# A change to a kernel

A Trainium2 kernel in Tile for eight cores. Each change is traced through the code before it is run; then its result is given, and at the end why.

## The inputs

From the reference program:

~~~python
kernel_name = 'mk_seq_postln_d1_jaxref_r4_3f31a7'
_drawn_inputs = setup_float32
def setup_float32(seed: int=0):
    np.random.seed(seed)
    _w = jnp.asarray
    def _L0_attn_setup():
        import math
        import jax, jax.numpy as jnp
        import numpy as np
        NUM_HEADS = 32
        HIDDEN = 1024
        HEAD_DIM = HIDDEN // NUM_HEADS
        NEG_INF = -1e+30
        def _alibi_slopes(n: int) -> jnp.ndarray:
            cp2 = 2 ** math.floor(math.log2(n))
            base = 2.0 ** (-2.0 ** (-(math.log2(cp2) - 3)))
            slopes = base ** np.arange(1, cp2 + 1, dtype=np.float64)
            if cp2 != n:
                extra_base = 2.0 ** (-2.0 ** (-(math.log2(2 * cp2) - 3)))
                rem = min(cp2, n - cp2)
                extra = extra_base ** np.arange(1, 1 + 2 * rem, 2, dtype=np.float64)
                slopes = np.concatenate([slopes, extra])
            return jnp.asarray(slopes, dtype=jnp.float32)
        key = jax.random.key(0)
        k1, k2, k3 = jax.random.split(key, 3)
        B, S = (2, 512)
        hidden_states = jax.random.normal(k1, (B, S, HIDDEN), dtype=jnp.float32)
        Wqkv = jax.random.normal(k2, (HIDDEN, NUM_HEADS * HEAD_DIM + 2 * HEAD_DIM), dtype=jnp.float32) * 0.02
        Wo = jax.random.normal(k3, (HIDDEN, HIDDEN), dtype=jnp.float32) * 0.02
        return {'hidden_states': hidden_states, 'Wqkv': Wqkv, 'Wo': Wo}
    _L0_attn_in = _L0_attn_setup()
    def _L0_ffn_setup():
        import jax, jax.numpy as jnp
        import numpy as np
        GROUP_SIZE = 128
        QMAX = 7.0
        QMIN = -8.0
        def quantize_dequantize(w):
            out_f, in_f = w.shape
            wg = w.reshape(out_f, in_f // GROUP_SIZE, GROUP_SIZE)
            absmax = jnp.max(jnp.abs(wg), axis=-1, keepdims=True)
            scale = absmax / QMAX
            safe_scale = jnp.where(scale > 0, scale, 1.0)
            q = jnp.clip(jnp.round(wg / safe_scale), QMIN, QMAX)
            wq = q * scale
            return wq.reshape(out_f, in_f)
        key = jax.random.key(0)
        k1, k2, k3 = jax.random.split(key, 3)
        B, S, D_IN, D_OUT = (4, 512, 1024, 1024)
        x = jax.random.normal(k1, (B, S, D_IN), dtype=jnp.float32)
        weight = jax.random.normal(k2, (D_OUT, D_IN), dtype=jnp.float32) * 0.02
        bias = jax.random.normal(k3, (D_OUT,), dtype=jnp.float32) * 0.02
        return {'x': x, 'weight': weight, 'bias': bias}
    _L0_ffn_in = _L0_ffn_setup()
    _d = {'L0_attn_hidden_states': _L0_attn_in['hidden_states'], 'L0_attn_Wqkv': _L0_attn_in['Wqkv'], 'L0_attn_Wo': _L0_attn_in['Wo'], 'L0_ffn_weight': _L0_ffn_in['weight'], 'L0_ffn_bias': _L0_ffn_in['bias']}
    _x0 = _d['L0_attn_hidden_states']
    _d['L0_attn_hidden_states'] = jax.random.normal(jax.random.fold_in(jax.random.key(0), 1), (4, 1024, 1024), dtype=_x0.dtype)
    del _x0
    return _d
def setup_float32(seed=0):
    import zlib
    import numpy as np
    out = dict(_drawn_inputs(seed))
    spreads = {}
    factors = {'L0_ffn_bias': 3.407}
    for name, (base, spread) in spreads.items():
        noise = np.random.default_rng([zlib.crc32(name.encode()), seed]).standard_normal(out[name].shape)
        drawn = base * np.exp(spread * noise) if base else spread * noise
        out[name] = jnp.asarray(drawn.astype(out[name].dtype))
    for name, factor in factors.items():
        out[name] = (out[name] * factor).astype(out[name].dtype)
    return out
def setup_inputs():
    return {k: jnp.asarray(v).astype(jnp.bfloat16) for k, v in setup_float32(0).items()}
~~~

## The kernel

This version passes the check below. Parts that the changes do not touch are left out, as marked.

~~~python
import math
import ml_dtypes
import numpy as np
import concourse.bass as bass
from concourse import mybir
from concourse.libnrt import PhysicalAddress, get_dma_mask_from_physical, logical_to_physical_core_id
AF = mybir.ActivationFunctionType
ALU = mybir.AluOpType
AX = mybir.AxisListType
ET = mybir.EngineType
BF = mybir.dt.bfloat16
F32 = mybir.dt.float32
I32 = mybir.dt.int32
H = 1024
NHEAD = 32
D = 32
EPS = 1e-5
MAGIC = 12582912.0
ARRIVAL = (0, 1, 3, 5, 4, 7, 2, 6)
NAUG = 3
# ... lines 21 to 23 left out
    base = 2.0 ** (-(2.0 ** (-(math.log2(NHEAD) - 3))))
# ... lines 25 to 27 left out
    for _ in range(n):
# ... lines 29 to 49 left out
    am = np.zeros((4, 5, NAUG, 512), bf)
# ... lines 51 to 54 left out
        am[r, 0, g], am[r, 1, g] = hi, lo
# ... lines 56 to 75 left out
def _exact(tc, ins, out, dist_d, id_d):
    nc = tc.nc
    x, wqkv, wo = ins["L0_attn_hidden_states"], ins["L0_attn_Wqkv"], ins["L0_attn_Wo"]
    wf, bias = ins["L0_ffn_weight"], ins["L0_ffn_bias"]
# ... lines 80 to 85 left out
    ):
        ident = wp.tile([128, 128], BF, name="x_id")
        nc.sync.dma_start(out=ident[:], in_=id_d[:, :])
        wq = wp.tile([128, 8, H + 64], BF, name="x_wq")
        nc.sync.dma_start(out=wq[:], in_=wqkv[:, :].rearrange("(t p) n -> p t n", p=128))
        wos = wp.tile([128, 8, H], BF, name="x_wo")
        nc.sync.dma_start(out=wos[:], in_=wo[:, :].rearrange("(t p) n -> p t n", p=128))
        bb = wp.tile([128, H], BF, name="x_bb")
# ... lines 94 to 98 left out
        epst = wp.tile([128, 1], F32, name="x_eps")
        nc.vector.memset(epst[:], EPS)
        wall = wp.tile([128, 8, H], BF, name="x_wall")
        wk4 = wp.tile([128, 8, 4, 32], BF, name="x_wk4")
        nc.vector.tensor_copy(wk4[:], wq[:, :, None, H:H + 32].broadcast_to([128, 8, 4, 32]))
        def transpose8(dst, src):
            tp = pg.tile([128, 8, 128], BF, name="x_tp", tag="g")
# ... lines 106 to 124 left out
        xT = wp.tile([128, 8, H], BF, name="x_xT")
# ... lines 126 to 128 left out
        def norm(r):
            bs = wk.tile([128, 2, 6], F32, name="x_bs")
            for hh in range(2):
                nc.vector.bn_stats(bs[:, hh, :], r[:, 512 * hh:512 * hh + 512])
            ag = wk.tile([128, 2], F32, name="x_ag")
# ... lines 134 to 138 left out
        with tc.For_i(0, 4, 1) as b:
# ... lines 140 to 153 left out
            with tc.For_i(0, 1024, 128) as q0:
# ... lines 155 to 167 left out
                at = wk.tile([128, H], BF, name="x_at")
                for h in range(NHEAD):
                    g, r = divmod(h, 4)
                    sl = slice(32 * r, 32 * r + 32)
                    sp = ps.tile([128, 2, 512], F32, name="x_s")
# ... lines 173 to 189 left out
                aT = wk.tile([128, 8, 128], BF, name="x_aT")
                transpose8(aT[:], at)
                r = wk.tile([128, H], F32, name="x_r")
                for hh in range(2):
                    rp = pg.tile([128, 512], F32, name="x_rp", tag="g")
# ... lines 195 to 201 left out
                for hh in range(2):
                    up = pg.tile([128, 512], F32, name="x_up", tag="g")
# ... lines 204 to 211 left out
def kernel(tc, ins, outs):
# ... lines 213 to 228 left out
    pid = nc.sync.partition_id()
# ... lines 230 to 235 left out
    ):
# ... lines 237 to 239 left out
        wq = wp.tile([128, 8, H], BF, name="wq")
        wos = wp.tile([128, 8, H], BF, name="wos")
        ident = wp.tile([128, 128], BF, name="ident")
        ptab = wp.tile([128, 256], BF, name="ptab")
        am = wp.tile([128, NAUG, 512], BF, name="am")
        eh = wp.tile([128, 8, NHEAD - 4 * NAUG], F32, name="eh")
        vh = wp.tile([128, 8, NHEAD - 4 * NAUG, 33], BF, name="vh")
        sel = wp.tile([128, 8], F32, name="sel")
        wsh = wk.tile([128, 8, 128], BF, name="wsh", tag="rq")
        bb = wp.tile([128, H], BF, name="bb")
# ... lines 250 to 262 left out
        ones = wp.tile([128, 1], BF, name="ones")
        nc.vector.memset(ones[:], 1.0 / H)
        epst = wp.tile([128, 1], F32, name="epst")
# ... lines 266 to 278 left out
        rcs = wp.tile([128, 4, NHEAD], F32, name="rcs")
# ... lines 280 to 286 left out
        vv = wp.tile([128, 8, 32], BF, name="vv")
        krv = wk.tile([128, 8, 64], BF, name="krv", tag="rT")
        wall = wp.tile([128, 8, 8, 128], BF, name="wall")
        every = [wp.tile([128, 8, H], BF, name=f"every{j}") for j in range(4)]
        fin = xo
        xT = wp.tile([128, 8, 512], BF, name="xT")
        kt = wp.tile([128, 8, 128], BF, name="kt")
        va = wp.tile([128, 8, 33], BF, name="va")
        qt = [wp.tile([128, 512], BF, name=f"qt{g}") for g in range(8)]
        NP = 3
        pt = [wp.tile([128, 4, H], BF, name=f"pt{i}") for i in range(NP)]
# ... lines 298 to 300 left out
        with tc.collective(replica_groups=[list(range(8))], shared_outs=[krv[:], vv[:], wall[:], flags[:]] + [e[:] for e in every], sems=22) as cc, tc.manual_schedule(engines={ET.PE, ET.DVE, ET.Activation}):
            k_sem, w_sem, v_sem = cc.sems[0], cc.sems[1], cc.sems[6]
# ... lines 303 to 320 left out
            for j in range(4):
                tp = psg.tile([128, 8, 128], BF, name="tp", tag="gen")
# ... lines 323 to 344 left out
            for arm in tc.SwitchCoreId([ET.Pool], n=128):
                dst = PhysicalAddress.from_phys(logical_to_physical_core_id(arm.logical ^ 1))
                mask = get_dma_mask_from_physical(arm.pa.phys, dst.phys)
                n = bin(get_dma_mask_from_physical(dst.phys, arm.pa.phys)).count("1")
                cc.remote_dma(krv[:], kto[:], remote_sem=k_sem, pid=dst.pnc, routing_id=dst.rid, dma_engine_mask=mask)
                cc.remote_dma(vv[64:128], vv[0:64], remote_sem=v_sem, pid=dst.pnc, routing_id=dst.rid, dma_engine_mask=mask)
                cc.wait_inc(k_sem, n, acquire=[krv[:]])
                cc.wait_inc(v_sem, n, acquire=[vv[64:128]])
# ... lines 353 to 361 left out
            def qproj(g, c0, c1):
                st = {}
                def piece(t0, t1):
                    if t0 == 0:
                        st["qp"] = psg.tile([128, c1 - c0], F32, name="qp", tag="gen")
                    for t in range(t0, t1):
                        nc.tensor.matmul(st["qp"][:], wq[:, t, 128 * g:128 * g + 128], xT[:, t, c0:c1], start=(t == 0), stop=(t == 7))
                    if t1 == 8:
                        nc.vector.tensor_copy(qt[g][:, c0:c1], st["qp"][:])
                return lambda: piece(0, 4), lambda: piece(4, 8)
            def vheads(g):
                h0 = 4 * (g - NAUG)
                nc.gpsimd.tensor_tensor(out=vh[:, :, h0:h0 + 4, :], in0=va[:, :, None, :].broadcast_to([128, 8, 4, 33]), in1=eh[:, :, h0:h0 + 4, None].broadcast_to([128, 8, 4, 33]), op=ALU.mult)
            def wprep():
# ... lines 376 to 381 left out
                wc = wk.tile([128, 8, 128], BF, name="wc", tag="aT")
                wT = wk.tile([128, H], BF, name="wT", tag="rT")
                nc.vector.tensor_reduce(out=amx[:], in_=wsh[:], axis=AX.X, op=ALU.max, apply_absolute_value=True)
                nc.vector.tensor_scalar(out=scl[:], in0=amx[:], scalar1=1.0 / 7.0, scalar2=None, op0=ALU.mult)
                nc.vector.tensor_scalar(out=saf[:], in0=scl[:], scalar1=0.0, scalar2=None, op0=ALU.is_le)
                nc.vector.tensor_tensor(out=saf[:], in0=saf[:], in1=scl[:], op=ALU.add)
                nc.vector.reciprocal(saf[:], saf[:])
                def scales():
                    nc.gpsimd.tensor_tensor(out=wf32[:], in0=wsh[:], in1=saf[:, :, None].broadcast_to([128, 8, 128]), op=ALU.mult)
                def rounds():
                    nc.vector.tensor_scalar(out=wf32[:], in0=wf32[:], scalar1=MAGIC, scalar2=MAGIC, op0=ALU.add, op1=ALU.subtract)
                def clips():
                    nc.vector.tensor_scalar(out=wf32[:], in0=wf32[:], scalar1=7.0, scalar2=-8.0, op0=ALU.min, op1=ALU.max)
                    nc.gpsimd.tensor_tensor(out=wf32[:], in0=wf32[:], in1=scl[:, :, None].broadcast_to([128, 8, 128]), op=ALU.mult)
                    nc.gpsimd.tensor_tensor(out=idw[:], in0=ident[:, None, :].broadcast_to([128, 8, 128]), in1=sel[:, :, None].broadcast_to([128, 8, 128]), op=ALU.mult)
                def sums(h):
                    nc.vector.tensor_reduce(out=ws[:, h:h + 1], in_=wf32[:, 4 * h:4 * h + 4, :], axis=AX.XY, op=ALU.add)
                    if h:
                        nc.vector.tensor_scalar(out=ws[:, 0:1], in0=ws[:, 0:1], scalar1=ws[:, 1:2], scalar2=1.0, op0=ALU.add, op1=ALU.add)
                        nc.vector.tensor_scalar(out=ws[:, 0:1], in0=ws[:, 0:1], scalar1=-1.0 / H, scalar2=None, op0=ALU.mult)
                def centre(h):
                    sl = slice(4 * h, 4 * h + 4)
                    nc.vector.scalar_tensor_tensor(out=wc[:, sl, :], in0=wf32[:, sl, :], scalar=ws[:, 0:1], in1=idw[:, sl, :], op0=ALU.add, op1=ALU.add)
                def share():
                    wtp = psg.tile([128, 8, 128], BF, name="wtp", tag="gen")
                    for t in range(8):
                        nc.tensor.transpose(wtp[:, t, :], wc[:, t, :], ident[:])
                    nc.vector.tensor_copy(wT[:], wtp[:].rearrange("p a b -> p (a b)"))
                    inc = cc.remote_dma_broadcast_einops(wall[:].rearrange("p r i o -> p r (i o)"), wT[:], remote_sem=w_sem, repeat="R p f -> S p R f")
                    cc.wait_inc(w_sem, inc, acquire=[wall[:]])
                return scales, rounds, clips, lambda: sums(0), lambda: sums(1), lambda: centre(0), lambda: centre(1), share
            npt = [0]
            def attention(j, g, at):
                P = pt[npt[0] % NP]
                npt[0] += 1
                blocks = [(2 * j + 1, 64, 64)] + [(kb, 0, 128) for kb in range(2 * j, -1, -1)]
                units, cur, width = [], [], 0
                for b in blocks:
                    if width + b[2] > 512:
                        units.append(cur)
                        cur, width = [], 0
                    cur.append(b)
                    width += b[2]
                units.append(cur)
                def scores(u, col):
                    n = sum(b[2] for b in u)
                    sp = [pss.tile([128, 2, 512], F32, name="sp", tag="s") for _ in range(2)]
                    o = 0
                    for bi, (kb, c0, w) in enumerate(u):
                        c = 128 * j + c0
                        for r in range(4):
                            nc.tensor.matmul(sp[r // 2][:, r % 2, o:o + w], kt[32 * r:32 * r + 32, kb, :], qt[g][32 * r:32 * r + 32, c:c + w], start=(bi == 0), stop=(g >= NAUG), skip_group_check=True)
                        if g < NAUG:
                            for r in range(4):
                                nc.tensor.matmul(sp[r // 2][:, r % 2, o:o + w], ptab[32 * r:32 * r + 5, 128:256], am[32 * r:32 * r + 5, g, c - 64 * kb:c - 64 * kb + w], start=False, stop=True, skip_group_check=True)
                        o += w
                    for a in range(2):
                        nc.scalar.activation(P[:, 2 * a:2 * a + 2, col:col + n], sp[a][:, :, 0:n], AF.Exp)
                nb = len(blocks)
# ... lines 441 to 448 stand in the diff
                            mv = va[:, kb, :] if g < NAUG else vh[:, kb, 4 * (g - NAUG) + r, :]
                            nc.tensor.matmul(pv[:, r, :], P[:, r, 128 * bi:128 * bi + 128], mv, start=(r == 0 and bi == 0), stop=(bi == nb - 1), skip_group_check=True)
                    if b1 == nb:
# ... lines 452 to 457 stand in the diff
                for u in units:
                    steps.append((lambda u=u, col=col: scores(u, col), mask if b0 == 0 else None, lambda b0=b0, b1=b0 + len(u): pvs(b0, b1)))
# ... lines 460 to 499 stand in the diff
                    tp = psg.tile([128, 8, 128], BF, name="atp", tag="gen")
                    for t in range(8):
                        nc.tensor.transpose(tp[:, t, :], at[:, t, :], ident[:])
                    st["aT"] = wk.tile([128, 8, 128], BF, name="aT")
                    nc.vector.tensor_copy(st["aT"][:], tp[:])
                    st["rT"] = wk.tile([128, 8, 128], BF, name="rT")
                    st["rq"] = wk.tile([128, 8, 128], BF, name="rq")
                def wo_b(ho):
                    if ho % 4 == 0:
                        st["rp"] = psg.tile([128, 4, 128], F32, name="rp", tag="gen")
                    rp = st["rp"]
                    for t in range(8):
                        nc.tensor.matmul(rp[:, ho % 4, :], wos[:, t, 128 * ho:128 * ho + 128], st["aT"][:, t, :], start=(t == 0), stop=(t == 7), skip_group_check=True)
                    if ho % 4 == 3:
                        sl = slice(ho - 3, ho + 1)
# ... lines 515 to 531 stand in the diff
                        rstd = wk.tile([128, 1], F32, name="rstd")
                        rsqrt(rstd[:], v[:, 1:2])
                        e.tensor_tensor(out=v[:, 2:3], in0=v[:, 1:2], in1=rstd[:], op=ALU.mult)
                    e.tensor_scalar(out=v[:, 3:4], in0=v[:, 0:1], scalar1=-EPS, scalar2=EPS * EPS, op0=ALU.mult, op1=ALU.add)
                    st["v"] = v
                    st["u"] = wk.tile([128, 2, 512], F32, name="u")
                    st["bs"] = wk.tile([128, 2, 6], F32, name="bs")
# ... lines 539 to 545 stand in the diff
                    if q % 4 == 3:
                        nc.vector.scalar_tensor_tensor(out=st["u"][:, hh, :], in0=bb[:, 512 * hh:512 * hh + 512], scalar=st["v"][:, 2:3], in1=up[:], op0=ALU.mult, op1=ALU.add)
                        later.append(lambda: nc.vector.bn_stats(st["bs"][:, hh, :], st["u"][:, hh, :]))
                def ln():
# ... lines 550 to 557 stand in the diff
                        e.tensor_tensor(out=w[:, 0:1], in0=ag[:, 1:2], in1=st["v"][:, 3:4], op=ALU.add)
                        rsqrt(w[:, 1:2], w[:, 0:1])
                    e.tensor_scalar(out=w[:, 2:3], in0=ag[:, 0:1], scalar1=-1.0, scalar2=w[:, 1:2], op0=ALU.mult, op1=ALU.mult)
                    st["w"] = w
                def norm():
# ... lines 563 to 595 stand in the diff
                e.tensor_scalar(out=c[:, 2, :], in0=f, scalar1=1e34, scalar2=None, op0=ALU.is_le)
                e.tensor_tensor(out=c[:, 0, :], in0=c[:, 0, :], in1=c[:, 1, :], op=ALU.mult)
                cb = wk.tile([128, 128], BF, name="cb", bufs=1)
                e.tensor_tensor(out=cb[:], in0=c[:, 0, :], in1=c[:, 2, :], op=ALU.mult)
                return cb
            def gather(cb):
                cp = psg.tile([128, 1], F32, name="cp", tag="gen")
                nc.tensor.matmul(cp[:], cb[:], one[:], start=True, stop=True)
                nc.scalar.activation(mine[:, 0:1], cp[:], AF.Identity, bias=c128[:, 0:1], scale=-1.0)
                inc = cc.remote_dma_broadcast_einops(flags[:], mine[:], remote_sem=cc.sems[14], repeat="R p f -> S p R f")
                cc.wait_inc(cc.sems[14], inc, acquire=[flags[:]])
            def verdict():
                fs = wk.tile([128, 1], BF, name="fs", bufs=1)
                with nc.allow_low_precision("counts"):
                    nc.vector.tensor_reduce(out=fs[:], in_=flags[:], axis=AX.XY, op=ALU.max)
                fp = psg.tile([1, 1], F32, name="fp", tag="gen")
                nc.tensor.matmul(fp[:], fs[:], one[:], start=True, stop=True)
# ... lines 613 to 707 stand in the diff
            fill[2] += [lambda: vheads(4)]
            fill[5] += [lambda: vheads(5)]
            fill[7] += [lambda: vheads(6)]
            fill[9] += [lambda: vheads(7)]
            after = dict(zip((1, 4, 5, 8, 9, 10, 11, 14), wprep_))
            def back(v):
                if n[0] == 0:
                    v[1]()
                if pend and pend[0][1] is not None:
                    pend[0][1]()
                slot()
                v[2]()
                while later:
                    later.pop(0)()
                n[0] += 1
                if n[0] in after:
                    after[n[0]]()
                if v[3] is not None:
                    v[3]()
            def queue(fs):
                for q, f in enumerate(fs):
                    if q < len(fill):
# ... lines 730 to 736 stand in the diff
                    s_()
                    if (j, g, si) == (3, 0, 1):
                        for f in qproj(0, 0, 384):
                            f()
                    if (j, g, si) == (3, 0, 0):
# ... lines 742 to 784 stand in the diff
~~~

## The check

Each version is built for the chip and then run in the instruction-level simulator with its race detector on. The run must end, and the outputs must be finite and agree with the reference within bounds. A version can fail by a data race, a semaphore race, a deadlock, NaN or inf, wrong values, a read of memory that it has not written, or a refusal by the build. The simulator fills memory that was never written with NaN and refuses most reads of bytes that still belong to an earlier tile. Tile gives a tile its slot at its first write; tiles of one tag take their slots in the order in which the code first writes them, while other ready work may be reordered; a deadlock over slots is found when the kernel is built.

## Change 1, to the kernel above

~~~diff
--- before.py
+++ after.py
@@ -441,8 +441,8 @@
                 st = {}
                 def pvs(b0, b1):
                     if b0 == 0:
-                        st["pv"] = psg.tile([128, 4, 33], F32, name="pv", tag="gen")
-                    pv = st["pv"]
+                        st["t"] = psg.tile([128, 272], F32, name="pv", tag="gen")
+                    pv = st["t"][:, 0:132].rearrange("p (r d) -> p r d", r=4)
                     for r in range(4):
                         for bi in range(b0, b1):
                             kb = blocks[bi][0]
@@ -452,6 +452,8 @@
                         rc = rcs[:, j, 4 * g:4 * g + 4].rearrange("p (r o) -> p r o", o=1)
                         nc.vector.reciprocal(rc, pv[:, :, 32:33])
                         nc.vector.tensor_tensor(out=at[:, g, :].rearrange("p (r d) -> p r d", r=4), in0=pv[:, :, 0:32], in1=rc.broadcast_to([128, 4, 32]), op=ALU.mult)
+                        while hooks:
+                            hooks.pop(0)(st["t"][:, 264:266])
                 def mask():
                     nc.vector.tensor_tensor(out=P[:, :, 64:192], in0=P[:, :, 64:192], in1=ptab[:, None, 0:128].broadcast_to([128, 4, 128]), op=ALU.mult)
                 steps, col, b0 = [], 64, 0
@@ -460,40 +462,71 @@
                     col += sum(b[2] for b in u)
                     b0 += len(u)
                 return steps, P
-            def attention0(p, at):
+            def attention20(g, at):
                 P = pt[npt[0] % NP]
                 npt[0] += 1
-                blocks = [(1, 64, 64), (0, 0, 128)]
-                Pv = P[:].rearrange("p h (s c) -> p h s c", c=512)
-                def scores():
+                if g < NP:
+                    nc.gpsimd.memset(P[:, :, 256:320], 0.0)
+                Pv = P[:].rearrange("p h (s c) -> p h s c", c=256)
+                st = {}
+                def pieces(blocks):
                     sp = [pss.tile([128, 2, 512], F32, name="sp", tag="s") for _ in range(2)]
-                    for k in range(2):
-                        g, o = 2 * p + k, 192 * k
-                        for kb, c, w in blocks:
+                    o = 0
+                    for j, kb, c0, w in blocks:
+                        c = 128 * j + c0
+                        for r in range(4):
+                            nc.tensor.matmul(sp[r // 2][:, r % 2, o:o + w], kt[32 * r:32 * r + 32, kb, :], qt[g][32 * r:32 * r + 32, c:c + w], start=(o == 0), stop=(g >= NAUG), skip_group_check=True)
+                        if g < NAUG:
                             for r in range(4):
-                                nc.tensor.matmul(sp[r // 2][:, r % 2, o:o + w], kt[32 * r:32 * r + 32, kb, :], qt[g][32 * r:32 * r + 32, c:c + w], start=(o == 0), stop=(g >= NAUG), skip_group_check=True)
-                            if g < NAUG:
-                                for r in range(4):
-                                    nc.tensor.matmul(sp[r // 2][:, r % 2, o:o + w], ptab[32 * r:32 * r + 5, 128:256], am[32 * r:32 * r + 5, g, c - 64 * kb:c - 64 * kb + w], start=False, stop=True, skip_group_check=True)
-                            o += w
+                                nc.tensor.matmul(sp[r // 2][:, r % 2, o:o + w], ptab[32 * r:32 * r + 5, 128:256], am[32 * r:32 * r + 5, g, c - 64 * kb:c - 64 * kb + w], start=False, stop=True, skip_group_check=True)
+                        o += w
+                    return sp
+                def scores1():
+                    sp = pieces([(0, 1, 64, 64), (0, 0, 0, 128), (2, 5, 64, 64), (2, 4, 0, 128)])
                     for a in range(2):
-                        nc.scalar.activation(Pv[:, 2 * a:2 * a + 2, :, 64:256], sp[a][:, :, 0:384].rearrange("p h (s c) -> p h s c", c=192), AF.Exp)
+                        nc.scalar.activation(Pv[:, 2 * a:2 * a + 2, 0:2, 64:256], sp[a][:, :, 0:384].rearrange("p h (s c) -> p h s c", c=192), AF.Exp)
+                def scores2():
+                    sp = pieces([(2, kb, 0, 128) for kb in (3, 2, 1, 0)])
+                    for a in range(2):
+                        nc.scalar.activation(P[:, 2 * a:2 * a + 2, 512:1024], sp[a][:], AF.Exp)
                 def mask():
-                    for k in range(2):
-                        (nc.vector if p == 1 else nc.gpsimd).tensor_tensor(out=Pv[:, :, k, 64:192], in0=Pv[:, :, k, 64:192], in1=ptab[:, None, 0:128].broadcast_to([128, 4, 128]), op=ALU.mult)
-                def pvs():
-                    pv = psg.tile([128, 8, 33], F32, name="pv0", tag="gen")
-                    for k in range(2):
-                        g = 2 * p + k
+                    nc.vector.tensor_tensor(out=Pv[:, :, 0:2, 64:192], in0=Pv[:, :, 0:2, 64:192], in1=ptab[:, None, None, 0:128].broadcast_to([128, 4, 2, 128]), op=ALU.mult)
+                def pvs(bs):
+                    if bs[0][0] == 0:
+                        st["t"] = psg.tile([128, 272], F32, name="pv0", tag="gen")
+                    pv = st["t"][:, 0:264].rearrange("p (c r d) -> p c r d", c=2, r=4)
+                    for n_, (ci, kb, col) in enumerate(bs):
                         for r in range(4):
-                            for bi in range(2):
-                                kb = blocks[bi][0]
-                                mv = va[:, kb, :] if g < NAUG else vh[:, kb, 4 * (g - NAUG) + r, :]
-                                nc.tensor.matmul(pv[:, 4 * k + r, :], Pv[:, r, k, 128 * bi:128 * bi + 128], mv, start=(k == 0 and r == 0 and bi == 0), stop=(bi == 1), skip_group_check=True)
-                    rc = rcs[:, 0, 8 * p:8 * p + 8].rearrange("p (r o) -> p r o", o=1)
-                    nc.vector.reciprocal(rc, pv[:, :, 32:33])
-                    nc.vector.tensor_tensor(out=at[:, 2 * p:2 * p + 2, :].rearrange("p g (r d) -> p (g r) d", r=4), in0=pv[:, :, 0:32], in1=rc.broadcast_to([128, 8, 32]), op=ALU.mult)
-                return [(scores, mask, pvs)], P
+                            mv = va[:, kb, :] if g < NAUG else vh[:, kb, 4 * (g - NAUG) + r, :]
+                            nc.tensor.matmul(pv[:, ci, r, :], P[:, r, col:col + 128], mv, start=(col == 0 and r == 0), stop=(kb == 0), skip_group_check=True)
+                    if bs[-1][2] == 896:
+                        rc = rcs[:, 0:3:2, 4 * g:4 * g + 4]
+                        nc.vector.reciprocal(rc.rearrange("p c (r o) -> p c r o", o=1), pv[:, :, :, 32:33])
+                        nc.vector.tensor_tensor(out=at[:, :, g, :].rearrange("p c (r d) -> p c r d", r=4), in0=pv[:, :, :, 0:32], in1=rc.rearrange("p c (r o) -> p c r o", o=1).broadcast_to([128, 2, 4, 32]), op=ALU.mult)
+                        while hooks:
+                            hooks.pop(0)(st["t"][:, 264:266])
+                return [
+                    (scores1, mask, lambda: pvs([(0, 1, 0), (0, 0, 128), (1, 5, 256), (1, 4, 384)])),
+                    (scores2, None, lambda: pvs([(1, 3, 512), (1, 2, 640), (1, 1, 768), (1, 0, 896)])),
+                ], P
+            hooks = []
+            def store(j):
+                base = {0: 6, 1: 14}.get(j)
+                for arm in tc.SwitchCoreId([ET.Pool, ET.SP], n=128):
+                    r = arm.logical % 8
+                    if r != 0:
+                        dst = PhysicalAddress.from_phys(logical_to_physical_core_id(arm.logical - r))
+                        mask = get_dma_mask_from_physical(arm.pa.phys, dst.phys)
+                        cc.remote_dma(every[j][:, r, :], fin[j][:], remote_sem=cc.sems[2 + j] if base is None else cc.sems[base + r], pid=dst.pnc, routing_id=dst.rid, dma_engine_mask=mask)
+                    else:
+                        n = [bin(get_dma_mask_from_physical(logical_to_physical_core_id(arm.logical + d), arm.pa.phys)).count("1") for d in range(8)]
+                        for s in range(8) if base is None else ARRIVAL:
+                            if s and base is not None:
+                                cc.wait_inc(cc.sems[base + s], n[s], acquire=[every[j][:, s, :]])
+                            elif s == 1:
+                                cc.wait_inc(cc.sems[2 + j], sum(n[1:]), acquire=[every[j][:]])
+                            ov = out[s // 2].rearrange("(c two) h -> c two h", two=2)
+                            nc.sync.dma_start(out=ov[128 * j:128 * j + 128, s % 2, :], in_=fin[j][:] if s == 0 else every[j][:, s, :])
             def post(j, at):
                 st = {}
                 def tr():
@@ -515,17 +548,21 @@
                         nc.vector.tensor_tensor(out=st["rT"][:, sl, :], in0=rp[:], in1=xT[:, sl, 128 * j:128 * j + 128], op=ALU.add)
                         eng = nc.gpsimd if ho == 3 else nc.vector
                         eng.tensor_tensor(out=st["rq"][:, sl, :], in0=st["rT"][:, sl, :], in1=st["rT"][:, sl, :], op=ALU.mult)
-                def stats():
-                    sp_ = psg.tile([128, 2], F32, name="stp", tag="gen")
+                def stats(sp_=None):
+                    if sp_ is None:
+                        if j > 1:
+                            hooks.append(stats)
+                            return
+                        sp_ = pss.tile([128, 2], F32, name="stp", tag="s")[:]
                     for k, src in enumerate((st["rT"], st["rq"])):
                         for t in range(8):
-                            nc.tensor.matmul(sp_[:, k:k + 1], src[:, t, :], ones[:], start=(k == 0 and t == 0), stop=(t == 7), skip_group_check=True)
+                            nc.tensor.matmul(sp_[:, k:k + 1], src[:, t, :], ones[:], start=(j < 2 and k == 0 and t == 0), stop=(t == 7), skip_group_check=True)
                     mv = wk.tile([128, 2], F32, name="mv")
-                    nc.vector.tensor_copy(mv[:], sp_[:])
+                    nc.vector.tensor_copy(mv[:], sp_)
                     v = wk.tile([128, 4], F32, name="vv")
-                    e = nc.vector if j == 1 else nc.gpsimd
+                    e = nc.vector if j < 2 else nc.gpsimd
                     e.tensor_scalar(out=v[:, 0:1], in0=mv[:, 0:1], scalar1=mv[:, 0:1], scalar2=mv[:, 1:2], op0=ALU.mult, op1=ALU.subtract)
-                    if j == 1:
+                    if j < 2:
                         nc.scalar.activation(v[:, 2:3], v[:, 0:1], AF.Sqrt, bias=epst[:, 0:1], scale=-1.0)
                     else:
                         e.tensor_scalar(out=v[:, 1:2], in0=v[:, 0:1], scalar1=-1.0, scalar2=EPS, op0=ALU.mult, op1=ALU.add)
@@ -539,7 +576,7 @@
                 def ffn_q(q):
                     hh = q // 4
                     if q % 4 == 0:
-                        st["up"] = psg.tile([128, 512], F32, name="up", tag="gen")
+                        st["up"] = psg.tile([128, 512], F32, name="up", tag="gen") if j > 1 else pss.tile([128, 512], F32, name="up", tag="s")
                     up = st["up"]
                     for t in range(2 * (q % 4), 2 * (q % 4) + 2):
                         nc.tensor.matmul(up[:], st["rT"][:, t, :], wall[:, 4 * hh:4 * hh + 4, t, :], start=(t == 0), stop=(t == 7))
@@ -550,8 +587,8 @@
                     ag = wk.tile([128, 2], F32, name="ag")
                     nc.vector.bn_aggr(ag[:], st["bs"][:].rearrange("p a b -> p (a b)"))
                     w = wk.tile([128, 3], F32, name="w3")
-                    e = nc.vector if j == 1 else nc.gpsimd
-                    if j == 1:
+                    e = nc.vector if j < 2 else nc.gpsimd
+                    if j < 2:
                         nc.scalar.activation(w[:, 0:1], ag[:, 1:2], AF.Sqrt, bias=st["v"][:, 3:4])
                         nc.vector.reciprocal(w[:, 1:2], w[:, 0:1])
                     else:
@@ -563,33 +600,18 @@
                     w = st["w"]
                     nc.scalar.activation(fin[j][:], st["u"][:].rearrange("p a b -> p (a b)"), AF.Identity, bias=w[:, 2:3], scale=w[:, 1:2])
                 def send():
-                    sem = cc.sems[2 + j]
-                    for arm in tc.SwitchCoreId([ET.Pool, ET.SP], n=128):
-                        r = arm.logical % 8
-                        if r != 0:
-                            dst = PhysicalAddress.from_phys(logical_to_physical_core_id(arm.logical - r))
-                            mask = get_dma_mask_from_physical(arm.pa.phys, dst.phys)
-                            cc.remote_dma(every[j][:, r, :], fin[j][:], remote_sem=cc.sems[14 + r] if j == 1 else sem, pid=dst.pnc, routing_id=dst.rid, dma_engine_mask=mask)
-                        else:
-                            for s in ARRIVAL if j == 1 else range(8):
-                                n = [bin(get_dma_mask_from_physical(logical_to_physical_core_id(arm.logical + d), arm.pa.phys)).count("1") for d in range(8)]
-                                if s and j == 1:
-                                    cc.wait_inc(cc.sems[14 + s], n[s], acquire=[every[j][:, s, :]])
-                                elif s == 1:
-                                    cc.wait_inc(sem, sum(n[1:]), acquire=[every[j][:]])
-                                ov = out[s // 2].rearrange("(c two) h -> c two h", two=2)
-                                nc.sync.dma_start(out=ov[128 * j:128 * j + 128, s % 2, :], in_=fin[j][:] if s == 0 else every[j][:, s, :])
+                    store(j)
                 wo_ = [lambda q=q: wo_b(q) for q in range(8)]
                 ff = [lambda q=q: ffn_q(q) for q in range(8)]
                 if j == 3:
-                    return [[tr], wo_[0:1], wo_[1:2], wo_[2:3], wo_[3:4], wo_[4:5], wo_[5:6], wo_[6:8], ff[0:1] + [stats], ff[1:2], ff[2:3], ff[3:4], ff[4:6], ff[6:7], ff[7:8], [ln], [], [], [norm, send]]
+                    return [[tr]] + [wo_[q:q + 1] for q in range(6)] + [wo_[6:8], [], ff[0:1], ff[1:2] + [stats], ff[2:3], ff[3:4], ff[4:6], ff[6:8], [ln], [], [norm, send]]
                 if j == 2:
-                    return [[tr], wo_[0:4], wo_[4:8], ff[0:1] + [stats], ff[1:3], ff[3:4], ff[4:8], [ln], [norm, send]]
-                return tr, wo_, ff, stats, ln, norm, send
+                    return [[tr] + wo_[0:1], wo_[1:4], wo_[4:6], wo_[6:8], ff[0:2] + [stats], ff[2:3], ff[3:5], ff[5:8], [ln], [norm, send]]
+                return tr, wo_, ff, stats, ln, norm, send, st
             def judge():
                 e = nc.gpsimd
                 f = rcs[:].rearrange("p a b -> p (a b)")
-                c = wk.tile([128, 3, 128], F32, name="cmp", tag="u")
+                c = wk.tile([128, 3, 128], F32, name="cmp", tag="at")
                 e.tensor_tensor(out=c[:, 0, :], in0=f, in1=gt[:], op=ALU.mult)
                 e.tensor_scalar(out=c[:, 0, :], in0=c[:, 0, :], scalar1=1e20, scalar2=None, op0=ALU.is_le)
                 e.tensor_scalar(out=c[:, 1, :], in0=f, scalar1=1e-30, scalar2=None, op0=ALU.is_ge)
@@ -613,95 +635,60 @@
                 fi = wk.tile([1, 1], I32, name="fi", bufs=1)
                 nc.vector.tensor_copy(fi[:], fp[:])
                 return nc.values_load(fi[0:1, 0:1], min_val=0, max_val=16384)
-            def post_last(at):
-                j = 0
-                aT = wk.tile([128, 8, 128], BF, name="aT")
-                rT = wk.tile([128, 8, 128], BF, name="rT")
-                rq = wk.tile([128, 8, 128], BF, name="rq")
-                st = {}
-                def res():
-                    st["rp"] = pss.tile([128, 8, 128], F32, name="rp0", tag="s")
-                    for ho in range(8):
-                        nc.tensor.matmul(st["rp"][:, ho, :], ident[:], xT[:, ho, 0:128], start=(ho % 4 == 0), stop=False, skip_group_check=True)
-                def tr(p):
-                    tp = psg.tile([128, 4, 128], BF, name="atp0", tag="gen")
-                    for k in range(4):
-                        nc.tensor.transpose(tp[:, k, :], at[:, 2 * p + k, :], ident[:])
-                    nc.vector.tensor_copy(aT[:, 2 * p:2 * p + 4, :], tp[:])
-                def wo_g(p, h0=0, h1=8):
-                    for ho in range(h0, h1):
-                        for g in (2 * p, 2 * p + 1):
-                            nc.tensor.matmul(st["rp"][:, ho, :], wos[:, g, 128 * ho:128 * ho + 128], aT[:, g, :], start=False, stop=(g == 7), skip_group_check=True)
-                def tail(extra):
-                    rp = st["rp"]
-                    nc.vector.tensor_copy(rT[:, 0:4, :], rp[:, 0:4, :])
-                    nc.scalar.copy(rT[:, 4:8, :], rp[:, 4:8, :])
-                    nc.vector.tensor_tensor(out=rq[:, 0:4, :], in0=rT[:, 0:4, :], in1=rT[:, 0:4, :], op=ALU.mult)
-                    nc.scalar.activation(rq[:, 4:8, :], rT[:, 4:8, :], AF.Square)
-                    sp_ = pss.tile([128, 2], F32, name="stp0", tag="s")
-                    ups = [psg.tile([128, 512], F32, name="up0", tag="gen") for _ in range(2)] + [pss.tile([128, 2, 512], F32, name="up1", tag="s") for _ in range(2)]
-                    v = wk.tile([128, 4], F32, name="vv")
-                    mv = wk.tile([128, 2], F32, name="mv")
-                    u = wk.tile([128, 4, 256], F32, name="u")
-                    bs = wk.tile([128, 4, 6], F32, name="bs0")
-                    for _ in range(6):
-                        nc.tensor.matmul(ups[2][:, 1, 0:256], ident[:], xT[:, 0, 0:256], start=True, stop=True)
-                    extra()
-                    for q in range(4):
-                        up = ups[q][:, 0:256] if q < 2 else ups[q][:, 0, 0:256]
-                        for t in range(8):
-                            nc.tensor.matmul(up, rT[:, t, :], wall[:, 2 * q:2 * q + 2, t, :], start=(t == 0), stop=(t == 7))
-                        if q == 0:
-                            for k, src in enumerate((rT, rq)):
-                                for t in range(8):
-                                    nc.tensor.matmul(sp_[:, k:k + 1], src[:, t, :], ones[:], start=(k == 0 and t == 0), stop=(t == 7), skip_group_check=True)
-                            nc.vector.tensor_copy(mv[:], sp_[:])
-                            nc.vector.scalar_tensor_tensor(out=v[:, 0:1], in0=mv[:, 0:1], scalar=mv[:, 0:1], in1=mv[:, 1:2], op0=ALU.mult, op1=ALU.subtract)
-                            nc.scalar.activation(v[:, 2:3], v[:, 0:1], AF.Sqrt, bias=epst[:, 0:1], scale=-1.0)
-                            nc.vector.tensor_scalar(out=v[:, 3:4], in0=v[:, 0:1], scalar1=-EPS, scalar2=EPS * EPS, op0=ALU.mult, op1=ALU.add)
-                        nc.vector.scalar_tensor_tensor(out=u[:, q, :], in0=bb[:, 256 * q:256 * q + 256], scalar=v[:, 2:3], in1=up, op0=ALU.mult, op1=ALU.add)
-                        nc.vector.bn_stats(bs[:, q, :], u[:, q, :])
-                    ag = wk.tile([128, 2], F32, name="ag")
-                    nc.vector.bn_aggr(ag[:], bs[:].rearrange("p a b -> p (a b)"))
-                    w = wk.tile([128, 3], F32, name="w3")
-                    nc.scalar.activation(w[:, 0:1], ag[:, 1:2], AF.Sqrt, bias=v[:, 3:4])
-                    nc.vector.reciprocal(w[:, 1:2], w[:, 0:1])
-                    nc.vector.scalar_tensor_tensor(out=w[:, 2:3], in0=ag[:, 0:1], scalar=-1.0, in1=w[:, 1:2], op0=ALU.mult, op1=ALU.mult)
-                    nc.scalar.activation(fin[0][:, 512:1024], u[:, 2:4, :].rearrange("p a b -> p (a b)"), AF.Identity, bias=w[:, 2:3], scale=w[:, 1:2])
-                    nc.vector.tensor_scalar(out=fin[0][:, 0:512], in0=u[:, 0:2, :].rearrange("p a b -> p (a b)"), scalar1=ag[:, 0:1], scalar2=w[:, 1:2], op0=ALU.subtract, op1=ALU.mult)
-                    for arm in tc.SwitchCoreId([ET.Pool, ET.SP], n=128):
-                        r = arm.logical % 8
-                        if r != 0:
-                            dst = PhysicalAddress.from_phys(logical_to_physical_core_id(arm.logical - r))
-                            mask = get_dma_mask_from_physical(arm.pa.phys, dst.phys)
-                            cc.remote_dma(every[j][:, r, :], fin[j][:], remote_sem=cc.sems[6 + r], pid=dst.pnc, routing_id=dst.rid, dma_engine_mask=mask)
-                        else:
-                            for s in ARRIVAL:
-                                if s:
-                                    n = bin(get_dma_mask_from_physical(logical_to_physical_core_id(arm.logical + s), arm.pa.phys)).count("1")
-                                    cc.wait_inc(cc.sems[6 + s], n, acquire=[every[j][:, s, :]])
-                                ov = out[s // 2].rearrange("(c two) h -> c two h", two=2)
-                                nc.sync.dma_start(out=ov[128 * j:128 * j + 128, s % 2, :], in_=fin[j][:] if s == 0 else every[j][:, s, :])
-                return res, tr, wo_g, tail
+            def tail(st, extra):
+                rT, rq = st["rT"], st["rq"]
+                ups = [pss.tile([128, 512], F32, name="up1", tag="s") for _ in range(3)]
+                v = wk.tile([128, 4], F32, name="vv")
+                mv = wk.tile([128, 2], F32, name="mv")
+                u = wk.tile([128, 4, 256], F32, name="u")
+                bs = wk.tile([128, 4, 6], F32, name="bs0")
+                def ffn(q, t0, t1):
+                    for t in range(t0, t1):
+                        nc.tensor.matmul(ups[q][:, 0:256], rT[:, t, :], wall[:, 2 * q:2 * q + 2, t, :], start=(t == 0), stop=(t == 7))
+                def evac(q):
+                    nc.vector.scalar_tensor_tensor(out=u[:, q, :], in0=bb[:, 256 * q:256 * q + 256], scalar=v[:, 2:3], in1=ups[q][:, 0:256], op0=ALU.mult, op1=ALU.add)
+                    nc.vector.bn_stats(bs[:, q, :], u[:, q, :])
+                ffn(0, 0, 4)
+                ffn(1, 0, 4)
+                sp_ = psg.tile([128, 2], F32, name="stp1", tag="gen")
+                ffn(0, 4, 8)
+                for k, src in enumerate((rT, rq)):
+                    for t in range(8):
+                        nc.tensor.matmul(sp_[:, k:k + 1], src[:, t, :], ones[:], start=(k == 0 and t == 0), stop=(t == 7), skip_group_check=True)
+                nc.vector.tensor_copy(mv[:], sp_[:])
+                nc.vector.scalar_tensor_tensor(out=v[:, 0:1], in0=mv[:, 0:1], scalar=mv[:, 0:1], in1=mv[:, 1:2], op0=ALU.mult, op1=ALU.subtract)
+                nc.scalar.activation(v[:, 2:3], v[:, 0:1], AF.Sqrt, bias=epst[:, 0:1], scale=-1.0)
+                nc.vector.tensor_scalar(out=v[:, 3:4], in0=v[:, 0:1], scalar1=-EPS, scalar2=EPS * EPS, op0=ALU.mult, op1=ALU.add)
+                evac(0)
+                ffn(1, 4, 8)
+                evac(1)
+                extra()
+                ffn(2, 0, 8)
+                evac(2)
+                ups.append(psg.tile([128, 256], F32, name="up3", tag="gen"))
+                ffn(3, 0, 8)
+                evac(3)
+                ag = wk.tile([128, 2], F32, name="ag")
+                nc.vector.bn_aggr(ag[:], bs[:].rearrange("p a b -> p (a b)"))
+                w = wk.tile([128, 3], F32, name="w3")
+                nc.scalar.activation(w[:, 0:1], ag[:, 1:2], AF.Sqrt, bias=v[:, 3:4])
+                nc.vector.reciprocal(w[:, 1:2], w[:, 0:1])
+                nc.vector.scalar_tensor_tensor(out=w[:, 2:3], in0=ag[:, 0:1], scalar=-1.0, in1=w[:, 1:2], op0=ALU.mult, op1=ALU.mult)
+                nc.scalar.activation(fin[1][:, 512:1024], u[:, 2:4, :].rearrange("p a b -> p (a b)"), AF.Identity, bias=w[:, 2:3], scale=w[:, 1:2])
+                nc.vector.tensor_scalar(out=fin[1][:, 0:512], in0=u[:, 0:2, :].rearrange("p a b -> p (a b)"), scalar1=ag[:, 0:1], scalar2=w[:, 1:2], op0=ALU.subtract, op1=ALU.mult)
+                store(1)
             fill = []
             def slot():
                 for f in fill.pop(0) if fill else []:
                     f()
             stream, box = [], {}
-            for j in (3, 2, 1):
+            for j in (3, 20, 1):
                 for g in range(8):
                     def unit(j=j, g=g):
                         if g == 0:
-                            box[j] = wk.tile([128, 8, 128], BF, name="at")
-                        return attention(j, g, box[j]), box[j]
+                            box[j] = wk.tile([128, 8, 128], BF, name="at") if j != 20 else wq[:, 0:2, :].rearrange("p c (g d) -> p c g d", g=8)
+                        return (attention20(g, box[j]) if j == 20 else attention(j, g, box[j])), box[j]
                     stream.append((j, g, unit))
-            at0 = []
-            def unit0(p):
-                if p == 0:
-                    at0.append(wk.tile([128, 8, 128], BF, name="at"))
-                return attention0(p, at0[0]), at0[0]
-            for p in range(4):
-                stream.append((0, p, lambda p=p: unit0(p)))
             wprep_ = wprep()
             fill = [[f] for k in range(3, 8) for f in qproj(k, 0, 512)] + [[f] for k in range(1, 3) for f in qproj(k, 0, 384)]
             fill[1] += [lambda: vheads(3)]
@@ -730,7 +717,7 @@
                         fill[q] = fill[q] + f
                     else:
                         fill.append(f)
-            n, pend, post1, later, left = [0], [], [], [], []
+            n, pend, later = [0], [], []
             for j, g, unit in stream:
                 (steps, P), at = unit()
                 for si, (s_, mask_, pv_) in enumerate(steps):
@@ -742,43 +729,36 @@
                         for f in qproj(1, 384, 512) + qproj(2, 384, 512):
                             f()
                     fin_ = None
-                    if g == 7 and si == len(steps) - 1:
-                        if j == 1:
-                            def fin_(at=at):
-                                while len(fill) > 1:
-                                    slot()
-                                left.extend(fill.pop())
-                                post1.extend(post(1, at))
-                        else:
-                            def fin_(j=j, at=at):
-                                queue(post(j, at))
-                                if j == 2:
-                                    for t in pt:
-                                        nc.gpsimd.memset(t[:, :, 512:576], 0.0)
+                    if g == 7 and si == len(steps) - 1 and j != 1:
+                        def fin_(j=j, at=at):
+                            queue(post(3, at) if j == 3 else post(2, at[:, 1]))
                     pend.append((s_, mask_, pv_, fin_))
                     if len(pend) == 3:
-                        if post1 and not fill:
-                            tr, wo_, ff, stats, ln, norm, send = post1
-                            fill += [[tr], []]
                         back(pend.pop(0))
-            res, tr0, wo0, tail = post_last(at0[0])
             nc.scalar.activation(dum[:], P[:, 0, 64:65], AF.Sqrt)
             pend[1][1]()
-            for f in left + wo_[0:4] + [lambda: tr0(0)] + wo_[4:8] + [res, lambda: wo0(0)] + ff[0:1] + [stats, pend[0][2]] + ff[1:4]:
-                f()
-            later.pop(0)()
-            for f in ff[4:8] + [pend[1][2]]:
-                f()
-            later.pop(0)()
+            def run(fs):
+                for f in fs:
+                    f()
+            tr0, wo0, ff0, stats0, ln0, norm0, send0, _ = post(0, box[20][:, 0])
+            tr1, wo1, ff1, _, _, _, _, st1 = post(1, box[1])
+            def flush():
+                run(later)
+                later.clear()
+            slot()
+            pend[0][2]()
+            flush()
+            slot()
+            pend[1][2]()
+            flush()
+            while fill:
+                slot()
+                flush()
             cb = judge()
-            for f in [ln, norm, send]:
-                f()
-            wo0(1, 0, 4)
-            tr0(2)
-            wo0(1, 4, 8)
-            wo0(2)
-            wo0(3)
-            tail(lambda: gather(cb))
+            run([tr0] + wo0 + [tr1] + ff0[0:2] + wo1[0:2] + [stats0] + ff0[2:4] + wo1[2:4] + ff0[4:8])
+            flush()
+            run([ln0, norm0, send0] + wo1[4:8])
+            tail(st1, lambda: gather(cb))
             unsafe = verdict()
     with tc.If(unsafe > 0):
         _exact(tc, ins, out, dist_d, id_d)
~~~

### Trace

1. Hunks in order.
   - `attention`: `pv` becomes columns 0:132 of a `[128, 272]` F32 tile (tag "gen"); `hooks` run on columns 264:266.
   - `attention20` replaces `attention0`: query blocks 0 and 2 per head group. It touches `pt` columns 0:1024, `rcs` rows 0 and 2, tags "s" and "gen", and a Pool memset.
   - `store` replaces the two send bodies (sems 4, 5, 7 to 13, 15 to 21).
   - `stats` is deferred for j > 1, and takes tag "s" for j < 2.
   - `up` takes tag "s" for j < 2; vector and Sqrt forms now apply to j < 2.
   - `post` gets new slot lists; `cmp` moves to tag "at".
   - `post_last` becomes `tail(st, extra)` for block 1.
   - The stream becomes (3, 20, 1), with the block 20 result in `wq[:, 0:2, :]`; the ending is reordered.

2. `pt` layout. With c=256, `scores1` writes columns 64:256 and 320:512, and `scores2` writes 512:1024. `pvs` reads 128 columns at 0, 128, 256, ..., 896. Who zeroes 0:64 and 256:320? Columns 0:64 are not written by any printed score step (`col` starts at 64), and their initial value is in left-out lines that the old code also relied on. For 256:320, j=3 used `pt` eight times, so g=0,1,2 take pt[2], pt[0], pt[1], and `if g < NP` memsets each one. The last earlier users are j=3 g=5, 6, 7. When g=2 is created, `pend` holds only g=1's two steps, so g=7's reads are already recorded ahead of the memset, and Tile tracks the dependency. Later groups never overwrite 256:320 while j is 20. Block 1 then writes 64+448=512, covering 256:320 itself.

3. Scores. j=2 blocks are (5,64,64), (4..0). `scores1` sums 64+128+64+128=384 columns and `scores2` 512, one bank per r. `start=(o == 0)` clears each bank once, later columns overwrite on clear bits, and the `am` matmul adds. `am` indices: kb=5 gives 320-320=0; kb=0 gives 256:384, inside 512. `qt` columns 0:128 and 256:384 come from the `fill` qproj entries, 14 of them, consumed in backs 0 to 13, and from `qproj(0, 0, 384)` at (3,0,1). The first block 20 scores are recorded after back 13 (two pending of 16 issued). This holds.

4. PV. `start=(col == 0 and r == 0)` fires once, first, for the bank; the Trainium skill's PSUM page says that clears bits over the bank and written quadrants, so every other column's first write overwrites. Columns: 2·4·33=264, leaving 264:266 untouched; 272·4=1088 bytes, one bank. `stop` at kb==0. The normalise operands are [128,2,4,32], three free dimensions, as in `vheads`. The mask is [128,4,2,128], also three, on VectorE with both inputs in SBUF at partition 0.

5. Hooked stats use `start=(j < 2 and ...)`, False for j > 1. Does the first matmul add to old data? Columns 264 and 265 have clear bits after the `pv` tile's first_mm, so t=0 overwrites and t=1..7 add. The matmuls follow the reciprocal and multiply on the same tile, so Tile's bank-level dependency orders PE after VectorE.

6. Is `st["v"]` set before it is read? post(3) has 18 entries, used in backs 16 to 33. `stats` is entry 10, back 26, which is g=5's first half: the last column there is 384, so no hook runs. Back 27 runs `ff[2]`, then g=5's second half (896) and the hook. Back 28 runs `ff[3]`, which reads `v` and writes `u`. In time. ln is back 31, after ff[7] at back 30 and its flush.

7. post(2) is queued at back 31 when two entries remain, `[]` and `[norm, send]`. Entries fall in backs 32 to 37, then two explicit `slot()` calls, then the while loop. `stats` is entry 4, back 36; each block 1 step has b1 == nb (448 columns, one unit), so the hook runs in the same back, before `ff[3]` at entry 6. The merge puts post(3)'s norm ahead of post(2)'s wo_b(1:4), on separate `st` dictionaries.

8. "gen" slots; the depth is in left-out lines. Backs 17 to 20: rp plus pv0. Back 21: the second rp needs the first, released at ho==3 in back 20. Back 25: up with g=4's pv0. Back 29: second up, the first released at ff[3]. Two at once at most; the old `up` with `pv` open also needed two.

9. The "s" tag: score pairs need two. `ff0[0:2]` opens up, `stats0` opens stp, so two; stp is freed by the `mv` copy before `ff0[4:8]` opens the next. `tail`: ups[0] and ups[1] are written, and ups[2] first after `evac(0)` and `evac(1)`. In "gen", stp1, then cp, then up3, each with a reader already issued. Two slots suffice, and no reader depends on a later writer.

10. wk slots. `rT` of block 1 is first written at wo1[3], before `ff0[4:8]` reads block 0's. With one slot, VectorE would wait for PE's ff0[7]; PE's ff0[4] needs an "s" slot, and stp's is freed by the `mv` copy on VectorE, earlier in order. No cycle even then. `cmp` (3·128·4=1536 bytes) fits under "at" (2048); if it waits for `box[1]`, tr1 does not need `judge`, and `gather` comes after.

11. `wq` as storage: `qproj` readers end at back 13, first write at back 17, WAR tracked. `at[:, 1]` and `box[20][:, 0]` are [128,8,128]. Other `wq` uses in left-out lines would precede the stream.

12. `store`: j=0 waits on 7 to 13, j=1 on 15 to 21, each with its own sender; j=2, 3 wait on sems 4 and 5 for the sum of n[1:]. v_sem is 6 and flags 14, neither reused since s=0 never waits. Every core runs 3, 2, 0, flags, 1 in the same order, and no two of these share a semaphore. No overlap.

13. Ending: `pend[1][1]()` masks the last P, and the last back masked the one before it. `judge` follows both, so `rcs` row 1 is complete; rows 0 and 2 come from `rcs[:, 0:3:2]`, row 3 from j=3. stats0 runs before ff0[3]; both flushes precede ln0. In `tail`, wo1[4:8] has finished rT/rq before `ffn(0, 0, 4)`; `v` is written before `evac(0)`; bs0 gets four entries before bn_aggr. The tensor_scalar forms stay on VectorE or Pool, with no Pool operand in PSUM.

14. Nothing found fails. The riskiest access is the unstarted stats accumulation at columns 264:266, closed by the `pv` tile's own first `start`, with its timing checked in steps 6 and 7. Residual doubt lies in left-out pool depths. The forecast is a pass.

Verdict before the run: it passes the check (chance of passing: 80 in 100).

### Result

The version passed the check.

## Why change 1 passed

A near version read memory that it had not written, or went out of bounds:

~~~text
concourse.bass_interp.WorkerFailure: Worker process crashed during simulation: 1 (exit code 1), 2 (exit code 1), 3 (exit code 1), 4 (exit code 1), 5 (exit code 1), 6 (exit code 1), 7 (exit code 1), 8 (exit code 1)
Worker 1 raised RuntimeError: Attempt to read data for sbuf tensor bs_3248 (id: 84) accessed memory that's uninitialized
(The other workers' errors are in this exception's `raised`, and on stderr.)
~~~

From that version to this one:

~~~diff
--- before.py
+++ after.py
@@ -743,16 +743,19 @@
             tr0, wo0, ff0, stats0, ln0, norm0, send0, _ = post(0, box[20][:, 0])
             tr1, wo1, ff1, _, _, _, _, st1 = post(1, box[1])
+            def flush():
+                run(later)
+                later.clear()
             slot()
             pend[0][2]()
+            flush()
             slot()
             pend[1][2]()
+            flush()
             while fill:
                 slot()
-            run(later)
-            later.clear()
+                flush()
             cb = judge()
             run([tr0] + wo0 + [tr1] + ff0[0:2] + wo1[0:2] + [stats0] + ff0[2:4] + wo1[2:4] + ff0[4:8])
-            run(later)
-            later.clear()
+            flush()
             run([ln0, norm0, send0] + wo1[4:8])
             tail(st1, lambda: gather(cb))
~~~

The version holds because every deferred `bn_stats` is emitted before the `ln` that reads its result. `ffn_q` does not compute statistics itself: at q 3 and q 7 it does `later.append(lambda: nc.vector.bn_stats(...))`. `ln` then calls `nc.vector.bn_aggr` on `st["bs"]`. During the stream, `back` empties `later` after each slot.

The stream has 16 + 16 + 8 = 40 steps and 38 backs, so the last four entries of post(2)'s ten fall outside `back`. They are `ff[3:5]` and `ff[5:8]` in the two explicit `slot()` calls, then `[ln]` and `[norm, send]` in `while fill`. The `flush()` after each explicit slot emits block 2's two `bn_stats` before `ln`.

In the near version `run(later)` stood only after the `while`, so `ln` was emitted with both halves of block 2's `bs` unwritten. Its message, "sbuf tensor bs_3248 ... accessed memory that's uninitialized", fits that. It is block 2's tile: block 3's entries all run inside `back`, block 0's `ln0` follows a `run(later)` there and a `flush()` here, and `tail` names block 1's tile `bs0`.

The deciding rule, that a tile's writer must be emitted before its reader, comes from the code and the message. Tile orders accesses in the order traced and cannot supply a write that is traced later. The simulator's pass leaves the chip not run.

The trace in hindsight. The forecast was right. The place that decides the case was only half traced. Step 6 notes the flush at back 30 for block 3. Step 7 places block 2's entries correctly (backs 32 to 37, two slots, then the `while`) but checks only `v`, never that the two deferred `bn_stats` precede `ln`.

Step 13 miscounts in "both flushes precede ln0": `flush()` is called at four places before `ln0`, and only the last stands between `ff0[4:8]` and `ln0`. That one call emits both of block 0's `bn_stats`, so the step's conclusion about `ln0` holds.

The other recounted numbers agree with the code: 18 and 10 entries, columns 264:266, 1088 bytes, and the semaphores. Step 8 and the residual doubt in step 14 rested on left-out pool depths; the pass settles that those depths suffice for the build.

To carry over. When a software pipeline that drains a deferred list inside its step function is unrolled into a hand-written ending, check that every deferred write is emitted before the ending's first read of its tile, for each block whose entries spill past the last step.
